# A change to a kernel

A Trainium2 kernel in Tile. Each change is traced through the code before it is run; then its result is given, and at the end why.

## The inputs

From the reference program:

~~~python
kernel_name = 'mk_sandwich_d1_jaxref_r2_46a774'
_drawn_inputs = setup_inputs
def setup_inputs(seed: int=0):
    np.random.seed(seed)
    _w = jnp.asarray
    def _L0_attn_setup():
        import jax, jax.numpy as jnp
        import numpy as np
        from jax import lax
        B, T, D, H = (4, 2048, 512, 16)
        d = D // H
        key = jax.random.key(seed)
        k0, k1, k2, k3, k4 = jax.random.split(key, 5)
        s = 1.0 / np.sqrt(D)
        x = jax.random.normal(k0, (B, T, D), dtype=jnp.float32)
        Wv = jax.random.normal(k1, (D, D), dtype=jnp.float32) * s
        Wo = jax.random.normal(k2, (D, D), dtype=jnp.float32) * s
        Wg = jax.random.normal(k3, (H, D), dtype=jnp.float32) * s
        Wb = jax.random.normal(k4, (H, D), dtype=jnp.float32) * s
        return {'x': x, 'Wv': Wv, 'Wo': Wo, 'Wg': Wg, 'Wb': Wb}
    _L0_attn_in = _L0_attn_setup()
    def _L0_ffn_setup():
        import jax, jax.numpy as jnp
        import numpy as np
        LN_EPS = 0.001
        EPS = 1e-05
        QB = 128.0
        def ste_round(x):
            return x + jax.lax.stop_gradient(jnp.round(x) - x)
        key = jax.random.key(seed)
        k1, k2 = jax.random.split(key)
        x = jax.random.normal(k1, (4, 4096, 512), dtype=jnp.float32)
        weight = jax.random.normal(k2, (512, 512), dtype=jnp.float32) * 0.02
        ln_gamma = jnp.ones((512,), dtype=jnp.float32)
        ln_beta = jnp.zeros((512,), dtype=jnp.float32)
        return {'x': x, 'weight': weight, 'ln_gamma': ln_gamma, 'ln_beta': ln_beta}
    _L0_ffn_in = _L0_ffn_setup()
    _d = {'L0_attn_x': _L0_attn_in['x'], 'L0_attn_Wv': _L0_attn_in['Wv'], 'L0_attn_Wo': _L0_attn_in['Wo'], 'L0_attn_Wg': _L0_attn_in['Wg'], 'L0_attn_Wb': _L0_attn_in['Wb'], 'L0_ffn_weight': _L0_ffn_in['weight'], 'L0_ffn_ln_gamma': _L0_ffn_in['ln_gamma'], 'L0_ffn_ln_beta': _L0_ffn_in['ln_beta']}
    _x0 = _d['L0_attn_x']
    _d['L0_attn_x'] = jax.random.normal(jax.random.fold_in(jax.random.key(seed), 1), (4, 4096, 512), dtype=_x0.dtype)
    del _x0
    return _d
def setup_inputs(seed=0):
    import zlib
    import numpy as np
    out = dict(_drawn_inputs(seed))
    spreads = {'L0_ffn_ln_gamma': (1.0, 0.2), 'L0_ffn_ln_beta': (0.0, 0.1)}
    factors = {}
    for name, (base, spread) in spreads.items():
        noise = np.random.default_rng([zlib.crc32(name.encode()), seed]).standard_normal(out[name].shape)
        drawn = base * np.exp(spread * noise) if base else spread * noise
        out[name] = jnp.asarray(drawn.astype(out[name].dtype))
    for name, factor in factors.items():
        out[name] = (out[name] * factor).astype(out[name].dtype)
    return out
~~~

## The kernel

This version passes the check below. Lines that stand in the diff are not repeated here, as marked.

~~~python
from contextlib import ExitStack
import concourse.bass as bass
import concourse.tile as tile
from concourse import bass_isa, mybir
from concourse.masks import make_identity
from concourse._compat import with_exitstack
F32 = mybir.dt.float32
AF = mybir.ActivationFunctionType
ALU = mybir.AluOpType
AX = mybir.AxisListType
P = 128
AHEAD = 3
LN_EPS_OUTER = 1e-5
LN_EPS_FFN = 1e-3
EPS = 1e-5
QB = 128.0
ROUND = 12582912.0
@with_exitstack
def kernel_body(
    ctx: ExitStack,
    tc: tile.TileContext,
    x: bass.AP,
    wv: bass.AP,
    wo: bass.AP,
    wg: bass.AP,
    wb: bass.AP,
    wf: bass.AP,
    ln_g: bass.AP,
    ln_b: bass.AP,
    out: bass.AP,
):
    nc = tc.nc
    B, T, D = x.shape
# ... lines 34 to 56 stand in the diff
        nc.sync.dma_start(out=lng, in_=ln_g.rearrange("(k p) -> p k", p=P))
# ... lines 58 to 69 stand in the diff
        mv = pool.tile([P, 2], F32, tag="mv", name=f"mv_{name}")
        nc.vector.bn_aggr(mv, st)
# ... lines 72 to 86 stand in the diff
        with tc.tile_pool(name="raw", bufs=2) as rawp:
            for w, wt, n in ((wv, wvbT, "wv"), (wo, woT, "wo")):
                raw = rawp.tile([P, KC, D], F32, tag="raw", name=f"raw_{n}")
                nc.sync.dma_start(out=raw, in_=w.rearrange("(o p) i -> p o i", p=P))
                for k in range(KC):
                    ps = bank(f"ps_{n}_{k}")
                    for o in range(KC):
                        nc.tensor.transpose(
                            ps[:, o * P : (o + 1) * P], raw[:, o, k * P : (k + 1) * P], ident
                        )
                    nc.scalar.copy(wt[:, k, 0:D], ps)
            for w, wt, n in ((wg, wgT, "wg"), (wb, wvbT[:, :, D : D + H], "wb")):
                raw = rawp.tile([H, D], F32, tag="raw_s", name=f"raw_{n}")
                nc.sync.dma_start(out=raw, in_=w)
                ps = bank(f"ps_{n}")
                for k in range(KC):
                    nc.tensor.transpose(
# ... lines 104 to 368 stand in the diff
        wk = ph2.enter_context(tc.tile_pool(name="wk2", bufs=3))
        stat = ph2.enter_context(tc.tile_pool(name="stat2", bufs=6))
        wq = once.tile([P, KC, D], F32, name="wq")
        nc.sync.dma_start(out=wq, in_=wf.rearrange("(k p) u -> p k u", p=P))
        part = once.tile([P, 1], F32, name="part")
        nc.vector.tensor_reduce(
            part, wq.rearrange("p k u -> p (k u)"), AX.X, ALU.add, apply_absolute_value=True
        )
        beta = once.tile([P, 1], F32, name="beta")
        nc.gpsimd.partition_all_reduce(beta, part, P, bass_isa.ReduceOp.add)
        nc.vector.tensor_scalar_mul(beta, beta, 1.0 / (D * D))
        rbeta = once.tile([P, 1], F32, name="rbeta")
        nc.vector.tensor_scalar_add(rbeta, beta, EPS)
        nc.vector.reciprocal(rbeta, rbeta)
        nc.vector.tensor_scalar(wq, wq, rbeta, ROUND, ALU.mult, ALU.add)
        nc.vector.tensor_scalar(wq, wq, ROUND, 1.0, ALU.subtract, ALU.min)
        nc.vector.tensor_scalar_max(wq, wq, -1.0)
        gpart = once.tile([P, 1], F32, name="gpart")
        nc.vector.tensor_reduce(gpart, gmax, AX.X, ALU.max)
        gamma = once.tile([P, 1], F32, name="gamma")
        nc.gpsimd.partition_all_reduce(gamma, gpart, P, bass_isa.ReduceOp.max)
        qs = once.tile([P, 1], F32, name="qs")
        nc.vector.reciprocal(qs, gamma)
# ... lines 392 to 397 stand in the diff
            x1 = io.tile([P, D], F32, tag="x1", name=f"x1_{u}")
            nc.scalar.dma_start(out=x1, in_=x1_d[u])
# ... lines 400 to 410 stand in the diff
                nc.tensor.matmul(
# ... lines 412 to 424 stand in the diff
]
def kernel(**inputs):
    import numpy as _np
    import concourse.bacc as _bacc
    import concourse.tile as _tile
    from concourse import mybir as _mybir
    from concourse.bass_utils import run_bass_kernel_spmd as _run
    nc = _bacc.Bacc("TRN2", target_bir_lowering=False, num_devices=1)
    arrays, args = {}, []
    for name in _INS:
        a = _np.ascontiguousarray(inputs[name])
        arrays[f"in_{name}_dram"] = a
        args.append(nc.dram_tensor(f"in_{name}_dram", a.shape, _mybir.dt.from_np(a.dtype), kind="ExternalInput").ap())
    shape = tuple(inputs["L0_attn_x"].shape)
    args.append(nc.dram_tensor("out_0_dram", shape, _mybir.dt.float32, kind="ExternalOutput").ap())
    with _tile.TileContext(nc, schedule_with_timeline_sim=True) as tc:
        kernel_body(tc, *args)
    r = _run(nc, [arrays], core_ids=[0])
    return r.results[0]["out_0_dram"]
~~~

## The check

Each version is built for the chip and then run in the instruction-level simulator with its race detector on. The run must end, and the outputs must be finite and agree with the reference within bounds. A version can fail by a data race, a semaphore race, a deadlock, NaN or inf, wrong values, a read of memory that it has not written, or a refusal by the build. The simulator fills memory that was never written with NaN and refuses most reads of bytes that still belong to an earlier tile. Tile gives a tile its slot at its first write; tiles of one tag take their slots in the order in which the code first writes them, while other ready work may be reordered; a deadlock over slots is found when the kernel is built.

## Change 1, to the kernel above

~~~diff
--- before.py
+++ after.py
@@ -34,23 +34,25 @@
     H = wg.shape[0]
     DH = D // H
     KC = D // P
-    NCH = T // P
-    NT = B * NCH
+    NU = T // DH
     HQ = P // DH
     NQ = H // HQ
-    assert D == 512 and DH == 32 and T % P == 0 and B % 2 == 0
+    assert D == 512 and DH == 32 and HQ == B == 4 and T % (4 * DH) == 0
     const = ctx.enter_context(tc.tile_pool(name="const", bufs=1))
     dram = ctx.enter_context(tc.tile_pool(name="dram", bufs=1, space=bass.MemoryType.DRAM))
-    psum = ctx.enter_context(tc.tile_pool(name="psum", bufs=8, space=bass.MemoryType.PSUM))
-    x1_d = dram.tile([NT, P, D], F32, name="x1_d")
-    xn_d = dram.tile([NT, P, D], F32, name="xn_d")
+    psum = ctx.enter_context(tc.tile_pool(name="psum", bufs=4, space=bass.MemoryType.PSUM))
+    x1_d = dram.tile([NU, P, D], F32, name="x1_d")
+    xn_d = dram.tile([NU, P, D], F32, name="xn_d")
     def bank(name):
         return psum.tile([P, 512], F32, tag="bank", name=name)
+    def quad(name):
+        return psum.tile([P, 4, 512], F32, tag="quad", name=name, bufs=1)
     ident = const.tile([P, P], F32, name="ident")
     make_identity(nc, ident)
     mhalf = const.tile([P, H], F32, name="mhalf")
     nc.gpsimd.memset(mhalf, -0.5)
-    gmax = const.tile([P, NT], F32, name="gmax")
+    gmax = const.tile([P, NU], F32, name="gmax")
+    cst = const.tile([P, NU], F32, name="cst")
     lng = const.tile([P, KC], F32, name="lng")
     lnb = const.tile([P, KC], F32, name="lnb")
     with nc.allow_non_contiguous_dma(reason="two short vectors, once"):
@@ -58,12 +60,16 @@
         nc.sync.dma_start(out=lnb, in_=ln_b.rearrange("(k p) -> p k", p=P))
     def bcast(ap, shape, axis):
         return ap.unsqueeze(axis).to_broadcast(shape)
+    def quarters(b):
+        return slice(b * DH, (b + 1) * DH)
+    def power(pool, t, name):
+        r = pool.tile([P, 1], F32, tag="rstd", name=f"rstd_{name}")
+        nc.gpsimd.tensor_tensor(r, t, mhalf[:, 0:1], ALU.pow)
+        return r
     def rstd_of(pool, var, eps, name):
         t = pool.tile([P, 1], F32, tag="vpe", name=f"vpe_{name}")
         nc.gpsimd.tensor_scalar_add(t, var, eps)
-        r = pool.tile([P, 1], F32, tag="rstd", name=f"rstd_{name}")
-        nc.gpsimd.tensor_tensor(r, t, mhalf[:, 0:1], ALU.pow)
-        return r
+        return power(pool, t, name)
     def mean_var(pool, src, name):
         st = pool.tile([P, 6], F32, tag="st", name=f"st_{name}")
         nc.vector.bn_stats(st, src)
@@ -72,15 +78,16 @@
         return mv
     with ExitStack() as ph1:
         once = ph1.enter_context(tc.tile_pool(name="once", bufs=1))
-        upper = once.tile([P, P], F32, name="upper")
-        nc.gpsimd.memset(upper, 1.0)
-        nc.gpsimd.affine_select(
-            out=upper, in_=upper, compare_op=ALU.is_gt, fill=0.0,
-            base=0, pattern=[[1, P]], channel_multiplier=-1,
-        )
-        eye = once.tile([P, DH, DH], F32, name="eye")
-        nc.gpsimd.memset(eye, 0.0)
-        nc.gpsimd.memset(eye.rearrange("p t s -> p (t s)")[:, :: DH + 1], 1.0)
+        mneg = once.tile([P, DH], F32, name="mneg")
+        diag = once.tile([P, DH], F32, name="diag")
+        nc.gpsimd.memset(mneg, -1.0)
+        nc.gpsimd.memset(diag, 1.0)
+        for b in range(B):
+            s = quarters(b)
+            nc.gpsimd.affine_select(
+                out=mneg[s, :], in_=mneg[s, :], compare_op=ALU.is_gt, fill=0.0,
+                base=0, pattern=[[1, DH]], channel_multiplier=-1,
+            )
         wvbT = once.tile([P, KC, D + H], F32, name="wvbT")
         woT = once.tile([P, KC, D], F32, name="woT")
         wgT = once.tile([P, KC, H], F32, name="wgT")
@@ -104,265 +111,307 @@
                         ps[:, k * H : (k + 1) * H], raw[:, k * P : (k + 1) * P], ident[:H, :H]
                     )
                 nc.scalar.copy(wt, ps[:, : KC * H].rearrange("p (k h) -> p k h", k=KC))
-        state = []
-        for b in range(B):
-            s_ = once.tile([P, NQ, P], F32, name=f"state_{b}")
-            nc.vector.memset(s_, 0.0)
-            state.append(s_)
+        S = once.tile([P, B, NQ, P], F32, name="state")
+        nc.vector.memset(S, 0.0)
+        NBD = 3
+        tbds = []
+        for i in range(NBD):
+            t_ = once.tile([P, H, P], F32, name=f"tbd_{i}")
+            nc.gpsimd.memset(t_, 0.0)
+            tbds.append(t_)
         wk = ph1.enter_context(tc.tile_pool(name="wk", bufs=2))
-        stat = ph1.enter_context(tc.tile_pool(name="stat", bufs=8))
-        pairs = [(b, c) for b in range(0, B, 2) for c in range(NCH)]
-        NP = len(pairs)
-        cx = {}
-        def prep(p, i):
-            b, c = pairs[p][0] + i, pairs[p][1]
-            n = f"{b}_{c}"
-            my = cx[p, i] = {}
-            xt = wk.tile([P, D], F32, tag="x", name=f"x_{n}", bufs=9)
-            nc.sync.dma_start(out=xt, in_=x[b, c * P : (c + 1) * P, :])
-            my["x"] = xt
-            mv = mean_var(stat, xt, f"a{n}")
-            rs = rstd_of(stat, mv[:, 1:2], LN_EPS_OUTER, f"a{n}")
-            yield
-            h = wk.tile([P, D], F32, tag="r", name=f"h_{n}", bufs=7)
-            nc.vector.tensor_scalar(h, xt, mv[:, 0:1], rs, ALU.subtract, ALU.mult)
-            sq = wk.tile([P, D], F32, tag="sq", name=f"sq_{n}")
+        stat = ph1.enter_context(tc.tile_pool(name="stat", bufs=14))
+        cx = [{} for _ in range(NU)]
+        GU = 4
+        groups = {}
+        def prep(i):
+            my = cx[i]
+            xt = wk.tile([P, D], F32, tag="x", name=f"x_{i}")
+            for b in range(B):
+                nc.sync.dma_start(out=xt[quarters(b), :], in_=x[b, i * DH : (i + 1) * DH, :])
+            mv = mean_var(stat, xt, f"a{i}")
+            rs = rstd_of(stat, mv[:, 1:2], LN_EPS_OUTER, f"a{i}")
+            nb = stat.tile([P, 1], F32, tag="nb", name=f"nb_a{i}")
+            nc.gpsimd.tensor_scalar(nb, mv[:, 0:1], rs, -1.0, ALU.mult, ALU.mult)
+            yield
+            h = wk.tile([P, D], F32, tag="h", name=f"h_{i}", bufs=13)
+            my["h"] = h
+            nc.scalar.activation(h, xt, AF.Identity, bias=nb, scale=rs)
+            ps = bank(f"ps_hT_{i}")
+            for k in range(KC):
+                nc.tensor.transpose(ps[:, k * P : (k + 1) * P], h[:, k * P : (k + 1) * P], ident)
+            hT = wk.tile([P, KC, P], F32, tag="hT", name=f"hT_{i}", bufs=3)
+            hN = wk.tile([P, KC, P], F32, tag="hN", name=f"hN_{i}", bufs=3)
+            my["hT"], my["hN"] = hT, hN
+            nc.scalar.copy(hT.rearrange("p k t -> p (k t)"), ps)
+            by_seq = "p k (b t) -> p k b t"
+            nc.scalar.copy(
+                hN.rearrange(by_seq, b=B)[:, :, :, : DH - 1],
+                ps.rearrange("p (k b t) -> p k b t", k=KC, b=B)[:, :, :, 1:],
+            )
+            if i > 0:
+                nc.gpsimd.tensor_copy(
+                    cx[i - 1]["hN"].rearrange(by_seq, b=B)[:, :, :, DH - 1 :],
+                    hT.rearrange(by_seq, b=B)[:, :, :, 0:1],
+                )
+            if i == NU - 1:
+                nc.gpsimd.memset(hN.rearrange(by_seq, b=B)[:, :, :, DH - 1 :], 0.0)
+            yield
+            sq = wk.tile([P, D], F32, tag="sq", name=f"sq_{i}")
             nc.scalar.activation(sq, h, AF.Square)
-            ss = stat.tile([P, H], F32, tag="ss", name=f"ss_{n}")
+            ss = stat.tile([P, H], F32, tag="ss", name=f"ss_{i}")
             nc.vector.tensor_reduce(ss, sq.rearrange("p (h d) -> p h d", h=H), AX.X, ALU.add)
-            yield
-            ps = bank(f"ps_hT_{n}")
-            for k in range(KC):
-                nc.tensor.transpose(ps[:, k * P : (k + 1) * P], h[:, k * P : (k + 1) * P], ident)
-            hT = wk.tile([P, KC, P + 1], F32, tag="hT", name=f"hT_{n}", bufs=5)
-            nc.scalar.copy(hT[:, :, 0:P], ps.rearrange("p (k t) -> p k t", k=KC))
-            my["hT"] = hT
-            if c > 0:
-                nc.gpsimd.tensor_copy(cx[p - 1, i]["hT"][:, :, P : P + 1], hT[:, :, 0:1])
-            if c == NCH - 1:
-                nc.gpsimd.memset(hT[:, :, P : P + 1], 0.0)
-            my["prepped"] = True
-            yield
-            nc.vector.tensor_scalar_max(ss, ss, 1e-24)
-            rn = stat.tile([P, H], F32, tag="rn", name=f"rn_{n}")
+            nc.gpsimd.tensor_scalar_max(ss, ss, 1e-24)
+            rn = stat.tile([P, H], F32, tag="rn", name=f"rn_{i}")
             nc.gpsimd.tensor_tensor(rn, ss, mhalf, ALU.pow)
-            h3 = h.rearrange("p (h d) -> p h d", h=H)
-            nc.gpsimd.tensor_tensor(h3, h3, bcast(rn, [P, H, DH], 2), ALU.mult)
-            my["r"] = h
-        def grams(p, i):
-            b, c = pairs[p][0] + i, pairs[p][1]
-            n = f"{b}_{c}"
-            my = cx[p, i]
-            r = my["r"]
-            ps = bank(f"ps_rT_{n}")
+            nrm = stat.tile([P, H], F32, tag="nrm", name=f"nrm_{i}")
+            nc.gpsimd.tensor_tensor(nrm, ss, rn, ALU.mult)
+            my["rn"], my["nrm"] = rn, nrm
+            yield
+        def grams(i):
+            my = cx[i]
+            hT, rn, nrm = my["hT"], my["rn"], my["nrm"]
+            half = D // 2
+            HH = H // 2
+            v = wk.tile([P, D], F32, tag="v", name=f"v_{i}", bufs=11)
+            my["v"] = v
+            ps1 = bank(f"ps_v1_{i}")
+            for k in range(KC):
+                nc.tensor.matmul(
+                    ps1[:, : half + H], lhsT=my["hN"][:, k, :], rhs=wvbT[:, k, half:],
+                    start=(k == 0), stop=(k == KC - 1),
+                )
+            for k in range(KC):
+                nc.tensor.matmul(
+                    ps1[:, half + H : half + 2 * H], lhsT=hT[:, k, :], rhs=wgT[:, k, :],
+                    start=(k == 0), stop=(k == KC - 1),
+                )
+            gb = stat.tile([P, 2, H], F32, tag="gb", name=f"gb_{i}")
+            nc.scalar.activation(
+                gb, ps1[:, half : half + 2 * H].rearrange("p (a h) -> p a h", a=2), AF.Sigmoid
+            )
+            nc.vector.tensor_tensor(
+                v[:, half:].rearrange("p (h d) -> p h d", h=HH),
+                ps1[:, :half].rearrange("p (h d) -> p h d", h=HH),
+                bcast(nrm[:, HH:], [P, HH, DH], 2), ALU.mult,
+            )
+            nc.gpsimd.tensor_tensor(gb, gb, bcast(rn, [P, 2, H], 1), ALU.mult)
+            bet = stat.tile([P, H], F32, tag="bet", name=f"bet_{i}")
+            nc.gpsimd.tensor_tensor(bet, gb[:, 0, :], rn, ALU.mult)
+            my["bet"], my["gr"] = bet, gb[:, 1, :]
+            mb = wk.tile([P, H, DH], F32, tag="mb", name=f"mb_{i}")
+            nc.gpsimd.tensor_tensor(
+                mb.rearrange("p (j q) t -> p j q t", j=HQ),
+                bcast(bet.rearrange("p (q j) -> p j q", j=HQ), [P, HQ, NQ, DH], 3),
+                mneg.unsqueeze(1).unsqueeze(1).to_broadcast([P, HQ, NQ, DH]), ALU.mult,
+            )
+            yield
+            ps0 = bank(f"ps_v0_{i}")
+            for k in range(KC):
+                nc.tensor.matmul(
+                    ps0[:, :half], lhsT=my["hN"][:, k, :], rhs=wvbT[:, k, :half],
+                    start=(k == 0), stop=(k == KC - 1),
+                )
+            nc.vector.tensor_tensor(
+                v[:, :half].rearrange("p (h d) -> p h d", h=HH),
+                ps0[:, :half].rearrange("p (h d) -> p h d", h=HH),
+                bcast(nrm[:, :HH], [P, HH, DH], 2), ALU.mult,
+            )
+            yield
+            g, u = divmod(i, GU)
+            pr_, w = divmod(u, 2)
+            if w == 0:
+                groups[g, pr_] = wk.tile(
+                    [P, 2, H, DH], F32, tag="nat", name=f"nat_{i}", bufs=3
+                )
+            nat = groups[g, pr_][:, w]
+            ps = quad(f"ps_gram_{i}")
             for q in range(NQ):
-                nc.tensor.transpose(ps[:, q * P : (q + 1) * P], r[:, q * P : (q + 1) * P], ident)
-            rT = wk.tile([P, NQ, P], F32, tag="rT", name=f"rT_{n}", bufs=4)
-            nc.scalar.copy(rT.rearrange("p q t -> p (q t)"), ps)
-            my["rT"] = rT
-            yield
-            at = wk.tile([P, H, P], F32, tag="at", name=f"at_{n}", bufs=4)
-            my["at"] = at
-            at_by = at.rearrange("p (q j) t -> p j q t", j=HQ)
-            for j0 in range(0, HQ, 2):
-                pss = [bank(f"ps_gram_{n}_{j0 + j}") for j in range(2)]
-                for q in range(NQ):
-                    for j in range(2):
-                        rows = slice((j0 + j) * DH, (j0 + j + 1) * DH)
-                        nc.tensor.matmul(
-                            pss[j][:, q * P : (q + 1) * P], lhsT=rT[rows, q, :],
-                            rhs=rT[rows, q, :], start=True, stop=True,
-                        )
-                for j in range(2):
-                    nc.vector.tensor_tensor(
-                        at_by[:, j0 + j, :, :], pss[j].rearrange("p (q t) -> p q t", q=NQ),
-                        bcast(upper, [P, NQ, P], 1), ALU.mult,
+                for j in range(HQ):
+                    rows = quarters(j)
+                    nc.tensor.matmul(
+                        ps[:, j, q * P : (q + 1) * P], lhsT=hT[rows, q, :],
+                        rhs=hT[rows, q, :], start=True, stop=True,
                     )
-                yield
-            while c + 1 < NCH and not cx[p + 1, i].get("prepped"):
-                yield
-            hT = my["hT"]
-            half = D // 2
-            v = wk.tile([P, D], F32, tag="v", name=f"v_{n}", bufs=4)
-            my["v"] = v
-            ps = bank(f"ps_v0_{n}")
-            for k in range(KC):
-                nc.tensor.matmul(
-                    ps[:, :half], lhsT=hT[:, k, 1 : P + 1], rhs=wvbT[:, k, :half],
-                    start=(k == 0), stop=(k == KC - 1),
-                )
-            nc.scalar.copy(v[:, :half], ps[:, :half])
-            ps = bank(f"ps_v1_{n}")
-            for k in range(KC):
-                nc.tensor.matmul(
-                    ps[:, : half + H], lhsT=hT[:, k, 1 : P + 1], rhs=wvbT[:, k, half:],
-                    start=(k == 0), stop=(k == KC - 1),
-                )
-            for k in range(KC):
-                nc.tensor.matmul(
-                    ps[:, half + H : half + 2 * H], lhsT=hT[:, k, 0:P], rhs=wgT[:, k, :],
-                    start=(k == 0), stop=(k == KC - 1),
-                )
-            nc.scalar.copy(v[:, half:], ps[:, :half])
-            gb = stat.tile([P, 2 * H], F32, tag="gb", name=f"gb_{n}")
-            nc.scalar.activation(gb, ps[:, half : half + 2 * H], AF.Sigmoid)
-            my["beta"], my["gate"] = gb[:, 0:H], gb[:, H : 2 * H]
-            nbeta = stat.tile([P, H], F32, tag="nbeta", name=f"nbeta_{n}")
-            nc.scalar.mul(nbeta, gb[:, 0:H], -1.0)
-            yield
-            if "nat" not in cx[p, 0]:
-                cx[p, 0]["nat"] = wk.tile([P, 2, H, DH], F32, tag="nat", name=f"nat_{p}")
-            nat = cx[p, 0]["nat"]
-            for k in range(P // DH):
-                s = slice(k * DH, (k + 1) * DH)
-                nc.gpsimd.tensor_tensor(
-                    nat[s, i, :, :], at[s, :, s], bcast(nbeta[s, :], [DH, H, DH], 2), ALU.mult
-                )
+            for b in range(B):
+                s = quarters(b)
+                nc.scalar.copy(
+                    nat[s].rearrange("p (j q) t -> p j q t", j=HQ),
+                    ps[s].rearrange("p j (q t) -> p j q t", q=NQ)[:, :, :, s],
+                )
+            nc.gpsimd.tensor_tensor(nat, nat, mb, ALU.mult)
             my["natted"] = True
-        def invert(p):
-            while not all(cx[p, i].get("natted") for i in range(2)):
-                yield
-            na = wk.tile([P, DH, DH], F32, tag="na", name=f"na_{p}")
-            nc.vector.transpose(na, cx[p, 0]["nat"].rearrange("p i h t -> p t (i h)"))
-            t = wk.tile([P, DH, DH], F32, tag="t", name=f"t_{p}")
-            nc.gpsimd.tensor_tensor(t, na, eye, ALU.add)
+            yield
+        def invert(g):
+            na = wk.tile([P, 2, DH, DH], F32, tag="na", name=f"na_{g}", bufs=1)
+            for a in range(2):
+                nc.vector.transpose(na[:, a], groups[g, a].rearrange("p u h t -> p t (u h)"))
+            nc.gpsimd.tensor_copy(
+                na.rearrange("p a t s -> p a (t s)")[:, :, :: DH + 1], bcast(diag, [P, 2, DH], 1)
+            )
             yield
             for s in range(1, DH - 1):
                 m = DH - 1 - s
-                pr = wk.tile([P, DH * DH // 4], F32, tag="pr", name=f"pr_{p}_{s}", bufs=3)
-                pr = pr[:, : m * s].rearrange("p (t n) -> p t n", n=s)
+                pr = wk.tile([P, 2 * (DH // 2) ** 2], F32, tag="pr", name=f"pr_{g}_{s}", bufs=3)
+                pr = pr[:, : 2 * m * s].rearrange("p (a t n) -> p a t n", a=2, n=s)
                 nc.vector.tensor_tensor(
-                    pr, bcast(na[:, s + 1 :, s], [P, m, s], 2), bcast(t[:, s, :s], [P, m, s], 1),
-                    ALU.mult,
-                )
-                nc.vector.tensor_tensor(t[:, s + 1 :, :s], t[:, s + 1 :, :s], pr, ALU.add)
-                if s % 3 == 0:
+                    pr, bcast(na[:, :, s + 1 :, s], [P, 2, m, s], 3),
+                    bcast(na[:, :, s, :s], [P, 2, m, s], 2), ALU.mult,
+                )
+                nc.vector.tensor_tensor(
+                    na[:, :, s + 1 :, :s], na[:, :, s + 1 :, :s], pr, ALU.add
+                )
+                if s % 2 == 0:
                     yield
-            q = wk.tile([P, 2, H, DH], F32, tag="q", name=f"q_{p}")
-            nc.vector.transpose(q.rearrange("p i h t -> p t (i h)"), t)
-            for i in range(2):
-                cx[p, i]["q"] = q[:, i, :, :]
-        def chain(p, i):
-            b, c = pairs[p][0] + i, pairs[p][1]
-            n = f"{b}_{c}"
-            my = cx[p, i]
-            S, rT, at, q, r = state[b], my["rT"], my["at"], my["q"], my["r"]
-            ps = bank(f"ps_rs_{n}")
-            for k in range(NQ):
-                nc.tensor.matmul(
-                    ps[:, k * P : (k + 1) * P], lhsT=rT[:, k, :], rhs=S[:, k, :],
-                    start=True, stop=True,
-                )
-            z = wk.tile([P, D], F32, tag="z", name=f"z_{n}")
-            nc.vector.tensor_tensor(z, my["v"], ps, ALU.subtract)
-            rs = wk.tile([P, D], F32, tag="rs", name=f"rs_{n}", bufs=4)
-            nc.scalar.copy(rs, ps)
-            yield
-            e = wk.tile([P, H, DH], F32, tag="e", name=f"e_{n}")
-            for k in range(P // DH):
-                s = slice(k * DH, (k + 1) * DH)
-                if k:
-                    ps = bank(f"ps_ae_{n}_{k}")
-                    for h in range(H):
+            for a in range(2):
+                q = wk.tile([P, 2, H, DH], F32, tag="q", name=f"q_{g}_{a}", bufs=3)
+                nc.vector.transpose(q.rearrange("p u h t -> p t (u h)"), na[:, a])
+                for w in range(2):
+                    cx[g * GU + 2 * a + w]["q"] = q[:, w]
+            yield
+        def apply(i):
+            my = cx[i]
+            h, v, q = my["h"], my["v"], my["q"]
+            tbd = tbds[i % NBD]
+            for b in range(B):
+                s = quarters(b)
+                nc.gpsimd.tensor_copy(tbd[s, :, s], q[s])
+            yield
+            psu = bank(f"ps_u_{i}")
+            psw = bank(f"ps_w_{i}")
+            for qq in range(NQ):
+                for src, ps in ((v, psu), (h, psw)):
+                    for j in range(HQ):
+                        hd = qq * HQ + j
                         nc.tensor.matmul(
-                            ps[s, h * DH : (h + 1) * DH], lhsT=at[: k * DH, h, s],
-                            rhs=e[: k * DH, h, :], start=True, stop=True,
+                            ps[quarters(j), qq * P : (qq + 1) * P],
+                            lhsT=src[:, hd * DH : (hd + 1) * DH], rhs=tbd[:, j * NQ + qq, :],
+                            start=True, stop=True,
                         )
-                    nc.vector.tensor_tensor(z[s, :], z[s, :], ps[s, :], ALU.subtract)
-                    yield
-                ps = bank(f"ps_tz_{n}_{k}")
-                for h in range(H):
-                    hs = slice(h * DH, (h + 1) * DH)
+            ut = wk.tile([P, NQ, P], F32, tag="ut", name=f"ut_{i}")
+            nc.scalar.copy(ut.rearrange("p q t -> p (q t)"), psu)
+            wt = wk.tile([P, NQ, P], F32, tag="wt", name=f"wt_{i}")
+            nc.scalar.mul(wt.rearrange("p q t -> p (q t)"), psw, -1.0)
+            my["ut"], my["wt"] = ut, wt
+            yield
+        def chain(i):
+            my = cx[i]
+            h, v, ut, wt = my["h"], my["v"], my["ut"], my["wt"]
+            ps = bank(f"ps_f_{i}")
+            for q in range(NQ):
+                nc.tensor.matmul(
+                    ps[:, q * P : (q + 1) * P], lhsT=ut[:, q, :], rhs=ident, is_transpose=True,
+                    start=(q == 0), stop=False, skip_group_check=True,
+                )
+            for q in range(NQ):
+                for b in range(B):
+                    s = quarters(b)
                     nc.tensor.matmul(
-                        ps[s, hs], lhsT=q[s, h, :], rhs=z[s, hs], start=True, stop=True
+                        ps[s, q * P : (q + 1) * P], lhsT=wt[:, q, s], rhs=S[:, b, q, :],
+                        start=False, stop=(q == NQ - 1), skip_group_check=True,
                     )
+            ps3 = ps.rearrange("p (h d) -> p h d", h=H)
+            if i < NU - 1:
+                e = wk.tile([P, D], F32, tag="e", name=f"e_{i}")
                 nc.vector.tensor_tensor(
-                    e[s, :, :], ps[s, :].rearrange("p (h d) -> p h d", h=H),
-                    bcast(my["beta"][s, :], [DH, H, DH], 2), ALU.mult,
-                )
-                yield
-            if c < NCH - 1:
-                ps = bank(f"ps_ds_{n}")
-                for k in range(NQ):
-                    nc.tensor.matmul(
-                        ps[:, k * P : (k + 1) * P], lhsT=r[:, k * P : (k + 1) * P],
-                        rhs=e[:, k * HQ : (k + 1) * HQ, :].rearrange("p h d -> p (h d)"),
-                        start=True, stop=True,
+                    e.rearrange("p (h d) -> p h d", h=H), ps3,
+                    bcast(my["bet"], [P, H, DH], 2), ALU.mult,
+                )
+            o = wk.tile([P, D], F32, tag="o", name=f"o_{i}")
+            nc.vector.tensor_tensor(o, v, ps, ALU.subtract)
+            if i < NU - 1:
+                psd = quad(f"ps_ds_{i}")
+                for q in range(NQ):
+                    for b in range(B):
+                        s = quarters(b)
+                        nc.tensor.matmul(
+                            psd[:, b, q * P : (q + 1) * P], lhsT=h[s, q * P : (q + 1) * P],
+                            rhs=e[s, q * P : (q + 1) * P], start=True, stop=True,
+                        )
+                for j in range(HQ):
+                    s = quarters(j)
+                    nc.vector.tensor_tensor(
+                        S[s, :, :, s], psd[s].rearrange("p b (q d) -> p b q d", q=NQ)[:, :, :, s],
+                        S[s, :, :, s], ALU.add,
                     )
-                for k in range(P // DH):
-                    s = slice(k * DH, (k + 1) * DH)
-                    nc.vector.tensor_tensor(
-                        S[s, :, s], ps[s, :].rearrange("p (q d) -> p q d", q=NQ)[:, :, s],
-                        S[s, :, s], ALU.add,
-                    )
-                yield
-            ps = bank(f"ps_o_{n}")
-            for h in range(H):
-                nc.tensor.matmul(
-                    ps[:, h * DH : (h + 1) * DH], lhsT=at[:, h, :], rhs=e[:, h, :],
-                    start=True, stop=True,
-                )
-            nc.vector.tensor_tensor(rs, rs, ps, ALU.add)
-            rs3 = rs.rearrange("p (h d) -> p h d", h=H)
-            nc.gpsimd.tensor_tensor(rs3, rs3, bcast(my["gate"], [P, H, DH], 2), ALU.mult)
-            my["o"] = rs
-        def post(p, i):
-            b, c = pairs[p][0] + i, pairs[p][1]
-            n = f"{b}_{c}"
-            u = b * NCH + c
-            my = cx[p, i]
+            o3 = o.rearrange("p (h d) -> p h d", h=H)
+            nc.gpsimd.tensor_tensor(o3, o3, bcast(my["gr"], [P, H, DH], 2), ALU.mult)
+            my["o"] = o
+            yield
+        def post(i):
+            my = cx[i]
             o = my["o"]
-            ps = bank(f"ps_oT_{n}")
+            ps = bank(f"ps_oT_{i}")
             for k in range(KC):
                 nc.tensor.transpose(ps[:, k * P : (k + 1) * P], o[:, k * P : (k + 1) * P], ident)
-            oT = wk.tile([P, KC, P], F32, tag="oT", name=f"oT_{n}")
+            oT = wk.tile([P, KC, P], F32, tag="oT", name=f"oT_{i}")
             nc.scalar.copy(oT.rearrange("p k t -> p (k t)"), ps)
-            yield
-            ps = bank(f"ps_wo_{n}")
+            xr = wk.tile([P, D], F32, tag="xr", name=f"xr_{i}")
+            for b in range(B):
+                nc.sync.dma_start(out=xr[quarters(b), :], in_=x[b, i * DH : (i + 1) * DH, :])
+            yield
+            ps = bank(f"ps_wo_{i}")
             for k in range(KC):
                 nc.tensor.matmul(
                     ps, lhsT=oT[:, k, :], rhs=woT[:, k, :], start=(k == 0), stop=(k == KC - 1)
                 )
-            y = wk.tile([P, D], F32, tag="y", name=f"y_{n}")
-            nc.scalar.copy(y, ps)
-            mv = mean_var(stat, y, f"b{n}")
-            rs = rstd_of(stat, mv[:, 1:2], LN_EPS_OUTER, f"b{n}")
-            yield
-            nc.vector.tensor_scalar(y, y, mv[:, 0:1], rs, ALU.subtract, ALU.mult)
-            x1 = my["x"]
-            nc.gpsimd.tensor_tensor(x1, x1, y, ALU.add)
-            nc.sync.dma_start(out=x1_d[u], in_=x1)
-            yield
-            mv = mean_var(stat, x1, f"c{n}")
-            rs = rstd_of(stat, mv[:, 1:2], LN_EPS_OUTER, f"c{n}")
-            yield
-            h = wk.tile([P, D], F32, tag="y", name=f"h2_{n}")
-            nc.vector.tensor_scalar(h, x1, mv[:, 0:1], rs, ALU.subtract, ALU.mult)
-            mv = mean_var(stat, h, f"d{n}")
-            rs = rstd_of(stat, mv[:, 1:2], LN_EPS_FFN, f"d{n}")
-            yield
-            h3 = wk.tile([P, D], F32, tag="h3", name=f"h3_{n}")
-            nc.vector.tensor_scalar(h3, h, mv[:, 0:1], rs, ALU.subtract, ALU.mult)
-            ps = bank(f"ps_xn_{n}")
+            mv = mean_var(stat, ps, f"b{i}")
+            rs = rstd_of(stat, mv[:, 1:2], LN_EPS_OUTER, f"b{i}")
+            nc.gpsimd.tensor_tensor(cst[:, i : i + 1], mv[:, 0:1], rs, ALU.mult)
+            x1 = wk.tile([P, D], F32, tag="x1", name=f"x1_{i}")
+            nc.vector.scalar_tensor_tensor(x1, ps, rs, xr, op0=ALU.mult, op1=ALU.add)
+            nc.sync.dma_start(out=x1_d[i], in_=x1)
+            yield
+            mv = mean_var(stat, x1, f"c{i}")
+            t = stat.tile([P, 1], F32, tag="vpe", name=f"vpe_c{i}")
+            nc.gpsimd.tensor_scalar(
+                t, mv[:, 1:2], 1.0 + LN_EPS_FFN, LN_EPS_OUTER * LN_EPS_FFN, ALU.mult, ALU.add
+            )
+            rs = power(stat, t, f"c{i}")
+            nb = stat.tile([P, 1], F32, tag="nb", name=f"nb_c{i}")
+            nc.gpsimd.tensor_scalar(nb, mv[:, 0:1], rs, -1.0, ALU.mult, ALU.mult)
+            h3 = wk.tile([P, D], F32, tag="h3", name=f"h3_{i}")
+            nc.scalar.activation(h3, x1, AF.Identity, bias=nb, scale=rs)
+            yield
+            ps = bank(f"ps_xn_{i}")
             for k in range(KC):
                 nc.tensor.transpose(ps[:, k * P : (k + 1) * P], h3[:, k * P : (k + 1) * P], ident)
-            xn = wk.tile([P, D], F32, tag="xn", name=f"xn_{n}")
+            xn = wk.tile([P, D], F32, tag="xn", name=f"xn_{i}")
             for k in range(KC):
                 nc.scalar.activation(
                     xn[:, k * P : (k + 1) * P], ps[:, k * P : (k + 1) * P], AF.Identity,
                     bias=lnb[:, k : k + 1], scale=lng[:, k : k + 1],
                 )
             nc.vector.tensor_reduce(
-                gmax[:, u : u + 1], xn, AX.X, ALU.max, apply_absolute_value=True
-            )
-            nc.sync.dma_start(out=xn_d[u], in_=xn)
-        for slot in range(-2, NP + 1):
-            todo = ((prep, slot + 2), (chain, slot), (grams, slot + 1), (post, slot - 1))
-            gens = [f(p, i) for f, p in todo if 0 <= p < NP for i in range(2)]
-            if 0 <= slot + 1 < NP:
-                gens.append(invert(slot + 1))
+                gmax[:, i : i + 1], xn, AX.X, ALU.max, apply_absolute_value=True
+            )
+            nc.sync.dma_start(out=xn_d[i], in_=xn)
+            yield
+        FAR = 2 * GU + 1
+        inv = None
+        for i in range(-FAR - 2, NU + 1):
+            gens = []
+            if 0 <= i < NU:
+                gens.append(chain(i))
+            if 0 <= i + 1 < NU:
+                gens.append(apply(i + 1))
+            if 0 <= i + FAR < NU:
+                gens.append(grams(i + FAR))
+            if 0 <= i - 1 < NU:
+                gens.append(post(i - 1))
+            if 0 <= i + FAR + 2 < NU:
+                gens.append(prep(i + FAR + 2))
+            g, late = divmod(i + GU + 1, GU)
+            if late == 0 and 0 <= g < NU // GU:
+                inv = invert(g)
+            last = late == GU - 1
             while gens:
                 gens = [g for g in gens if next(g, 0) is None]
+                if inv is not None and next(inv, 0) is not None:
+                    inv = None
+            while last and inv is not None:
+                if next(inv, 0) is not None:
+                    inv = None
     with ExitStack() as ph2:
         once = ph2.enter_context(tc.tile_pool(name="once2", bufs=1))
         io = ph2.enter_context(tc.tile_pool(name="io", bufs=2 * AHEAD))
@@ -392,6 +441,8 @@
         nc.vector.tensor_scalar_mul(qs, qs, QB)
         ys = once.tile([P, 1], F32, name="ys")
         nc.vector.tensor_scalar(ys, gamma, beta, 1.0 / QB, ALU.mult, ALU.mult)
+        ys2 = once.tile([P, 1], F32, name="ys2")
+        nc.vector.tensor_tensor(ys2, ys, ys, ALU.mult)
         def quantised(u):
             xq = io.tile([P, D], F32, tag="xq", name=f"xq_{u}")
             nc.sync.dma_start(out=xq, in_=xn_d[u])
@@ -400,11 +451,10 @@
             nc.vector.tensor_scalar(xq, xq, qs, QB - EPS, ALU.mult, ALU.min)
             nc.vector.tensor_scalar_max(xq, xq, -QB + EPS)
             return xq, x1
-        ahead = [quantised(u) for u in range(min(AHEAD, NT))]
-        for u in range(NT):
-            b, c = divmod(u, NCH)
+        ahead = [quantised(u) for u in range(min(AHEAD, NU))]
+        for u in range(NU):
             xq, x1 = ahead.pop(0)
-            if u + AHEAD < NT:
+            if u + AHEAD < NU:
                 ahead.append(quantised(u + AHEAD))
             ps = bank(f"ps_f_{u}")
             for k in range(KC):
@@ -412,13 +462,19 @@
                     ps, lhsT=xq[:, k * P : (k + 1) * P], rhs=wq[:, k, :],
                     start=(k == 0), stop=(k == KC - 1),
                 )
+            mv = mean_var(stat, ps, f"f{u}")
+            t = stat.tile([P, 1], F32, tag="vpe", name=f"vpe_f{u}")
+            nc.gpsimd.tensor_scalar(t, mv[:, 1:2], ys2, LN_EPS_OUTER, ALU.mult, ALU.add)
+            rs = power(stat, t, f"f{u}")
+            nc.gpsimd.tensor_tensor(rs, rs, ys, ALU.mult)
+            nb = stat.tile([P, 1], F32, tag="nb", name=f"nb_f{u}")
+            nc.gpsimd.tensor_scalar(nb, mv[:, 0:1], rs, cst[:, u : u + 1], ALU.mult, ALU.add)
+            nc.gpsimd.tensor_scalar_mul(nb, nb, -1.0)
             y = wk.tile([P, D], F32, tag="y", name=f"yf_{u}")
-            nc.scalar.activation(y, ps, AF.Identity, scale=ys)
-            mv = mean_var(stat, y, f"f{u}")
-            rs = rstd_of(stat, mv[:, 1:2], LN_EPS_OUTER, f"f{u}")
-            nc.vector.tensor_scalar(y, y, mv[:, 0:1], rs, ALU.subtract, ALU.mult)
-            nc.gpsimd.tensor_tensor(y, y, x1, ALU.add)
-            nc.sync.dma_start(out=out[b, c * P : (c + 1) * P, :], in_=y)
+            nc.scalar.activation(y, ps, AF.Identity, bias=nb, scale=rs)
+            nc.vector.tensor_tensor(y, y, x1, ALU.add)
+            for b in range(B):
+                nc.sync.dma_start(out=out[b, u * DH : (u + 1) * DH, :], in_=y[quarters(b), :])
 _INS = [
     "L0_attn_x", "L0_attn_Wv", "L0_attn_Wo", "L0_attn_Wg", "L0_attn_Wb",
     "L0_ffn_weight", "L0_ffn_ln_gamma", "L0_ffn_ln_beta",
~~~

### Trace

1. Hunks in diff order.
- Setup: NU = T // DH, asserts, PSUM pool to 4 plus tag `quad` (4 banks, bufs=1), `x1_d`/`xn_d`/`gmax` indexed by unit, new `cst`.
- Helpers: `quarters`, `power`.
- Constants: `mneg`, `diag` replace `upper`, `eye`.
- Phase 1: one `S`, three `tbd`, stat bufs=14, rewritten `prep`, `grams`, `invert`, new `apply`, rewritten `chain`, `post` and driver loop.
- Phase 2: `ys2`, LN read from PSUM, shift by `cst`, stores per quarter.

2. Shapes. B=4, T=4096, D=512, H=16, DH=32, HQ=NQ=KC=4, so NU=128 and all conditions of the assert hold. A unit is 4 sequences × 32 tokens. PSUM: `bank` is 2 KiB × 4, `quad` is 4·512·4 = 8 KiB × 1; together 16 KiB, exactly 8 banks. Each `j` or `b` plane of a quad is one bank.

3. SBUF in bytes, small tiles padded to 32.
- const: 512+64+512+512+32+32 = 1664.
- once: 128+128+8448+8192+256+8192+24576 = 49920.
- wk: x 4096, h 26624, hT and hN 12288, sq 4096, v 22528, mb 4096, nat 12288, na 8192, pr 6144, q 12288, and nine tags (ut, wt, e, o, oT, xr, x1, h3, xn) at 4096 = 36864; sum 149504.
- stat: 14·(5·32 + 64·3 + 128 + 64) = 7616.
- Total 208704. The Trainium skill's SBUF page gives about 208 KiB usable, 212992. About 4.2 KiB is left; the `raw` pool is closed before `wk` opens. It fits, with a thin margin.

4. Does the algebra hold with unnormalised h? With norm n, `v' = v·n`, `bet = beta·rn²`, `gr = gate·rn`. Then z' = v' − hS − Σ(h_s·h_t)·bet_s·z'_s equals n·z of the old code. `e = ps·bet` gives S the increment h·bet·z' = r·beta·z, and `(v' − z')·gate·rn` is the old `(rs + at·e)·gate`, because that sum was v − z. It agrees.

5. The mask: `affine_select` on `mneg[s, :]`, base 0, multiplier −1, keeps −1 where t exceeds the partition. Quarters 1 to 3 need the partition counted from the slice's start. The Trainium skill does not say; the instruction takes an operand with its own channels, so a relative count is the natural reading. This remains a small risk.

6. `grams`: `ps[:, j, q*P...]` uses rows of quarter j, so row tile j writes only bank j; the PSUM page's warning about two row tiles in one bank is not met. The copies take diagonal block (b,b) into order (j q). `mb` is built in the same (j q) order from `bet` as "(q j) -> j q". `ps1` holds two sequential groups, columns 0:272 and 272:288; the second start clears bits only after the first group has ended, so data stay.

7. The shifted input: `hN(n)` columns 0..30 come from `ps` 1..31, and column 31 from `prep(n+1)`. That runs at trip n−10, `grams(n)` at n−9, so it is written in code order first. For n=127 the memset in `prep(127)` writes it. No unwritten column is read.

8. `invert` in place: is N overwritten before use? Step s writes columns below s only and reads column s of rows above s, still original. Row s is complete after steps below s. Diagonals are never read as N. The slice `::33` of 1024 gives 32 elements, matching `diag`. `pr` needs 2·m·s ≤ 480 of 512. The 32×32 transposes keep quarters separate, giving (u h) partitions of one sequence, and return q[(b,s), u, h, t] = T[t,s].

9. Driver trips. i=−11: `prep(0)`; i=−9: `grams(0)`; i=−6: `grams(3)`; i=−5: (i+5)/4 = 0 starts `invert(0)`; i=−2 drains it; i=−1 `apply(0)` reads q; i=0 `chain(0)`. Middle, g=10: grams(43) at 34, invert starts at 35, ends by 38, apply(40) at 39. Last: i=128 runs only `post(127)`. Groups 0 to 31 are all covered. The comprehension's `g` does not leak.

10. Slots. At trip k:
- `prep(k+11)` writes h; live are k..k+11, 12 or 13 of 13. v has 10 or 11 of 11. hT/hN have 3 of 3, unit k+8 having been last read in trip k−1.
- gb and bet live about 11 of 14.
- nat: two tiles of g plus the first of g+1, and `invert` reads the old two in its first step.
- q: the second tile of g+1 takes the slot of q(g,0), last read by apply(4g+1) at trip 4g, while `invert(g+1)` needs 17 yields from trip 4g−1 at about five per trip, and so finishes around 4g+2.
- o: `chain(k)` writes o(k) while o(k−1) waits for `post`, 2 of 2.
- No PSUM tile is held over a yield. Each release lies earlier in code order than the write that needs it, so no cycle appears.

11. `apply`: `tbd[s, :, s]` fills diagonal blocks; the rest is zero from memset. Output at quarter j, K=128, M=32, plane `j*NQ + qq` matches head qq·4+j. Every start is True and nothing accumulates, so bit clearing does no harm.

12. `chain`: do the matmuls add onto the transposed data? The first transpose (q=0, start) clears the bank's bits in all four quadrants. Transposes q=1..3 meet clear bits on their own columns and overwrite. The PSUM page says an fp32 transpose sets its bits, unlike a bf16 one. Everything here is F32, so the 16 matmuls with start=False add −W·S. Output quarter b takes `wt[:, q, s]`, S plane b: T·v' − (T·h)·S, as step 4 needs. Whether the builder accepts `is_transpose` with stop=False cannot be read from these lines.

13. State update: row tile b writes bank b of `psd`; vector adds rows j, columns j only, so S stays block diagonal. One PSUM and one SBUF input, legal. S is memset whole before the first read.

14. `post`: x1 lacks the −mean·rs term, kept in `cst`. The next norm is shift-invariant; two norms fold to v(1+e2)+e1·e2, which is the coded constant. Phase 2 computes nb = −(mean·rs+cst), restoring the shift; `ys2` scales the variance and rs is then multiplied by ys. `bn_stats` reads 512 PSUM elements, one bank. GpSimd touches only SBUF in all new lines. `cst` columns 0..127 are all written in phase 1. Stores split y by quarter to `out[b, u*32:...]`, matching the loads.

15. Weighing: no definite fault. The riskiest new access is accumulation onto transposed data in `ps_f`; `start=(q == 0)` with F32 operands closes it under the bit rules. Remaining doubts are the mask's partition origin and the 4 KiB of space. The forecast is that the check is passed.

Verdict before the run: it passes the check (chance of passing: 85 in 100).

### Result

The version passed the check. It also gave the right result on a Trainium2 chip.

## Why change 1 passed

A near version read memory that it had not written, or went out of bounds:

~~~text
RuntimeError: Attempt to read data for sbuf tensor hN_0_201 (id: 33) accessed memory that's partially uninitialized
~~~

From that version to this one:

~~~diff
--- before.py
+++ after.py
@@ -135,5 +135,5 @@
             nc.gpsimd.tensor_scalar(nb, mv[:, 0:1], rs, -1.0, ALU.mult, ALU.mult)
             yield
-            h = wk.tile([P, D], F32, tag="h", name=f"h_{i}", bufs=12)
+            h = wk.tile([P, D], F32, tag="h", name=f"h_{i}", bufs=13)
             my["h"] = h
             nc.scalar.activation(h, xt, AF.Identity, bias=nb, scale=rs)
@@ -141,6 +141,6 @@
             for k in range(KC):
                 nc.tensor.transpose(ps[:, k * P : (k + 1) * P], h[:, k * P : (k + 1) * P], ident)
-            hT = wk.tile([P, KC, P], F32, tag="hT", name=f"hT_{i}", bufs=4)
-            hN = wk.tile([P, KC, P], F32, tag="hN", name=f"hN_{i}", bufs=4)
+            hT = wk.tile([P, KC, P], F32, tag="hT", name=f"hT_{i}", bufs=3)
+            hN = wk.tile([P, KC, P], F32, tag="hN", name=f"hN_{i}", bufs=3)
             my["hT"], my["hN"] = hT, hN
             nc.scalar.copy(hT.rearrange("p k t -> p (k t)"), ps)
@@ -390,5 +390,5 @@
         FAR = 2 * GU + 1
         inv = None
-        for i in range(-FAR - 1, NU + 2):
+        for i in range(-FAR - 2, NU + 1):
             gens = []
             if 0 <= i < NU:
@@ -400,6 +400,6 @@
             if 0 <= i - 1 < NU:
                 gens.append(post(i - 1))
-            if 0 <= i + FAR + 1 < NU:
-                gens.append(prep(i + FAR + 1))
+            if 0 <= i + FAR + 2 < NU:
+                gens.append(prep(i + FAR + 2))
             g, late = divmod(i + GU + 1, GU)
             if late == 0 and 0 <= g < NU // GU:
~~~

The tightest place is the last token column of `hN`. `prep(i)` fills columns 0 to 30 of its own tile, and column 31 only through `cx[i - 1]["hN"]`, which is written one unit later in the second advance of `prep`. `grams(n)` reads the whole tile as `lhsT=my["hN"][:, k, :]` in its first advance, so `prep(n+1)` must stand earlier in the code.

`prep(i + FAR + 2)` with FAR = 9 puts `prep(n+1)` at trip n−10 and `grams(n)` at trip n−9. The range starting at `-FAR - 2` = −11 lets `prep(0)` run at all. Unit 127 gets its column from the `memset`.

The near version used `prep(i + FAR + 1)`, so `prep(n+1)` shared trip n−9 with `grams(n)`, and `grams` stands before `prep` in `gens`. At trip −9 `grams(0)` read `hN_0` before `prep(1)` had written column 31. The message names a tensor `hN_0_201` as "partially uninitialized", which fits exactly that column. The rule is in the message: here a matmul's read of unwritten bytes is refused. The ordering comes from the code.

The trace in hindsight. The forecast was right. Step 7 decided it: trips n−10 and n−9 recount correctly. It did not mention that `grams` reads in its first advance while `prep` writes in its second, so within one shared trip the read would come first wherever `prep` stood in `gens`, which is what makes the whole trip of distance necessary; the final step ranked `ps_f` above this place.

Step 10 is false in "12 or 13 of 13" and "10 or 11": k..k+11 is 12 tiles of h, and k..k+9 is 10 of v. Counted by trip, each of these two tags has one spare.

Steps 5 (partition origin of the mask) and 12 (`is_transpose` with `stop=False`) rested on guesses. The pass settles both for the builder and simulator, and the correct chip result settles them for the chip. The 208704-byte total of step 3 recounts exactly.

To carry over. When software-pipelined stages are rescheduled and one stage completes the previous unit's tile, check that this write stands in code before the first advance of the reader, including the order of generators within one trip and the first trip of the range.
